# A change to a kernel

A Trainium2 kernel in raw Bass. Each change is traced through the code before it is run; then its result is given, and at the end why.

## The inputs

From the reference program:

~~~python
kernel_name = 'mk_lm_tower_d1_tok_ids1024_r4_afb59c'
~~~

The reference program's inputs, by name, type and shape:

~~~text
x: int32 [8, 512]
L0_tok_embeddings: float32 [8000, 256]
L0_attn_Wk: float32 [256, 256]
L0_attn_bk: float32 [256]
L0_attn_Wq: float32 [256, 256]
L0_attn_bq: float32 [256]
L0_attn_Wv: float32 [256, 256]
L0_attn_bv: float32 [256]
L0_attn_Wbeta: float32 [16, 256]
L0_attn_bbeta: float32 [16]
L0_attn_conv_k: float32 [256, 4]
L0_attn_conv_q: float32 [256, 4]
L0_attn_conv_v: float32 [256, 4]
L0_attn_rms_w: float32 [16]
L0_attn_Wout: float32 [256, 256]
L0_attn_bout: float32 [256]
L0_ffn_router_DE: float32 [256, 8]
L0_ffn_w_in_shared_FD: float32 [512, 256]
L0_ffn_w_out_shared_DF: float32 [256, 512]
L0_ffn_w_swiglu_FD: float32 [512, 256]
L0_ffn_w_in_eDF: float32 [8, 256, 512]
L0_ffn_w_swiglu_eDF: float32 [8, 256, 512]
L0_ffn_w_out_eFD: float32 [8, 512, 256]
~~~

## The kernel

This version passes the check below. Parts that the changes do not touch are left out, as marked.

~~~python
from contextlib import ExitStack
import numpy as np
import concourse.bass as bass
from concourse import mybir
P = 128
B, L, D = 8, 512, 256
H, DH = 16, 16
C = 32
TILES = L // P
NT = B * TILES
CH = P // C
KH = D // P
# ... lines 13 to 23 left out
WIDE = D + 4
AT_KK, AT_SCORES, AT_INVERSE, AT_BV, RECORD = 0, 2 * D, 2 * D + H * C, 2 * D + 2 * H * C, 3 * D + 2 * H * C
# ... lines 26 to 38 left out
    def wait(self, n=None):
        self.eng.wait_ge(self.sem, self.base + (self.n if n is None else n) + 1)
def consts():
# ... lines 42 to 50 left out
    add("ident", np.eye(P))
# ... lines 52 to 82 left out
    add("to_channels", back)
# ... lines 84 to 86 left out
def build(nc, ids, ids_lane, emb, wqkv, wbeta, wout, router, conv_w, qkv_b, bbeta, bout, rms, const, w_in, w_sw, w_out, out,
# ... lines 88 to 94 left out
    xn_dram = nc.dram_tensor("ffn_input_dram", [NT, P, D], F32, kind="Internal").ap()
    with ExitStack() as top:
        def sb(ctx, name, shape, dt=F32):
            return ctx.enter_context(nc.sbuf_tensor(name, shape, dt))
        def ps(ctx, name, shape):
            return ctx.enter_context(nc.psum_tensor(name, shape, F32))
        def sem(ctx, name):
            return ctx.enter_context(nc.semaphore(name))
        h = sb(top, "h", [P, NT, D])
# ... lines 104 to 110 left out
        def table(name):
            a, n = where[name]
            return cst[:, a:a + n] if a < KEPT else cst_early[:, a - KEPT:a - KEPT + n]
        ident = table("ident")
# ... lines 115 to 151 left out
        with ExitStack() as ctx:
            RING = 3
            h_in = sb(ctx, "h_in", [P, RING, TILES, D])
            bout_sb = sb(ctx, "bout_sb", [P, D])
            ids_sb = sb(ctx, "ids_sb", [P, 2, NT], I32)
            wqkv_sb = sb(ctx, "wqkv_sb", [P, KH, 3, D])
# ... lines 158 to 162 left out
            xhat = sb(ctx, "xhat", [P, TILES, D])
# ... lines 164 to 181 left out
            v_tok = sb(ctx, "v_tok", [P, TILES, D])
            bk = sb(ctx, "bk", [P, TILES, D])
            bv = sb(ctx, "bv", [P, TILES, D])
# ... lines 185 to 188 left out
            p_t = [ps(ctx, f"p_t{i}", [P, L]) for i in range(2)]
            p_p = [ps(ctx, f"p_p{i}", [P, L]) for i in range(2)]
            p_g = ps(ctx, "p_g", [P, 4, 2, 2, 2 * ROW])
# ... lines 192 to 219 left out
            to_heads = table("to_heads").rearrange("p (n r) -> p n r", r=32)
            to_channels = table("to_channels").rearrange("p (t n r) -> p t n r", t=TILES, r=P)
# ... lines 222 to 242 left out
            with nc.Block() as block:
                @block.sync
                def _(sp):
# ... lines 246 to 251 left out
                    sp.dma_start(out[NT], zero[:, 0, 0:D]).then_inc(s_slots, 16)
# ... lines 253 to 264 left out
                    for b in range(B):
# ... lines 266 to 271 left out
                        by_chunk(AT_KK, b, kk[:].rearrange("p t h w d -> p t (h w d)"), 2 * D)
                        for half in range(2):
# ... lines 274 to 277 left out
                            if half == 0:
                                sp.wait_ge(s_bv, b * 2 + 2)
                                by_chunk(AT_BV, b, bv, D)
# ... lines 281 to 293 left out
                def _(pool):
# ... lines 295 to 312 left out
                    pool.tensor_copy(zero[:, :, D:D + 1].bitcast(I32),
                                     table("no_token").unsqueeze(2)).then_inc(s_zero0, 1)
# ... lines 315 to 329 left out
                def _(pe):
                    def turn_x(b):
                        if b:
                            pe.wait_ge(s_vt, b * 2)
                        for k in range(KH):
                            for t in range(TILES):
                                pe.wait_ge(s_xhat, b * TILES + t + 1)
                                ins = pe.transpose(p_t[k][:, t * P:(t + 1) * P], xhat[:, t, k * P:(k + 1) * P], ident)
# ... lines 338 to 365 left out
                    def turn_v(b):
                        pe.wait_ge(s_cv, b * 6 + 6)
                        for u in range(2):
                            for s in range(4):
                                t, k = 2 * u + s // 2, s % 2
                                ins = pe.transpose(p_t[u][:, s * P:(s + 1) * P], cv[:, 2, k, t * P:(t + 1) * P], ident)
                            ins.then_inc(s_vtr, 1)
                    def spread_norms(b):
                        pe.wait_ge(s_rn, b + 1)
                        for n in range(4):
                            if n >= 2:
                                pe.wait_ge(s_nrm, b * 4 + n - 1)
                            for t in range(TILES):
                                ins = pe.matmul(p_n[(n + 1) % 2][:, t * P:(t + 1) * P], to_channels[:, t, n, :], rnorm[:],
                                                start=True, stop=True)
                            ins.then_inc(s_nb, 1)
                    def turn_k(b):
                        pe.wait_ge(s_nrm, b * 4 + 2)
                        pe.wait_ge(s_raw, b * 6 + 6)
                        for u in range(2):
                            for s in range(4):
                                t, k = 2 * u + s // 2, s % 2
                                ins = pe.transpose(p_p[u][:, s * P:(s + 1) * P], kT[:, k, t * P:(t + 1) * P], ident)
                            ins.then_inc(s_ktr, 1)
                    def turn_beta_k(b):
                        for u in range(2):
# ... lines 392 to 394 left out
                            for s in range(4):
                                t, k = 2 * u + s // 2, s % 2
                                ins = pe.transpose(p_p[u][:, s * P:(s + 1) * P], bk[:, t, k * P:(k + 1) * P], ident)
# ... lines 398 to 433 left out
                def _(act):
                    def root_of_variance(b):
                        cols = slice(b * TILES, (b + 1) * TILES)
                        act.wait_ge(s_var, TILES * (b + 1))
                        act.activation(std[:, cols], mv[:, cols, 1], ACT.Sqrt, bias=table("ln_eps")).then_inc(s_std, 1)
# ... lines 439 to 441 left out
                    for b in range(B):
                        for k in range(KH):
                            act.wait_ge(s_xtr, b * KH + k + 1)
                            act.copy(xT[:, k, :], p_t[k][:]).then_inc(s_xT, 1)
# ... lines 446 to 471 left out
                        for k in range(KH):
                            for e in range(2):
                                act.activation(kqM[:, k, 0, e, :], kT[:, k, :], ACT.Copy,
                                               scale=table("parity")[:, e:e + 1]).then_inc(s_km, 1)
                        act.wait_ge(s_nrm, b * 4 + 4)
                        for k in range(KH):
                            for e in range(2):
                                act.activation(kqM[:, k, 1, e, :], qT[:, k, :], ACT.Copy,
                                               scale=table("parity")[:, e:e + 1]).then_inc(s_qm, 1)
                        if b:
                            act.wait_ge(s_st, b * STORES)
                        for u in range(2):
                            act.wait_ge(s_ktr, b * 2 + u + 1)
                            act.copy(kk[:, 2 * u:2 * u + 2, :, 0, :].rearrange("p t h d -> p (t h) d"),
                                     p_p[u][:].rearrange("p (x d) -> p x d", d=DH)).then_inc(s_kt, 1)
                            for t in range(2 * u, 2 * u + 2):
                                act.activation(kk[:, t, :, 1, :], p_p[u][:, (t % 2) * D:(t % 2 + 1) * D].rearrange("p (h d) -> p h d", d=DH),
                                               ACT.Copy, scale=table("tri_before")[:, t:t + 1]).then_inc(s_ktri, 1)
# ... lines 490 to 495 left out
                def _(dve):
# ... lines 497 to 559 left out
                    for b in range(B):
# ... lines 561 to 570 left out
                        dve.wait_ge(s_norm, b + 1)
                        link.did(dve.tensor_scalar(norm[:], norm[:], 1e-6, None, ALU.add))
                        link.wait()
                        dve.reciprocal(rnorm[:], norm[:]).then_inc(s_rn, 1)
                        dve.wait_ge(s_eta, b + 1)
                        dve.tensor_scalar(eta[:], th[:], 0.5, 0.5, ALU.mult, ALU.add).then_inc(s_etas, 1)
                        dve.tensor_scalar(neta[:], th[:], -0.5, -0.5, ALU.mult, ALU.add).then_inc(s_etas, 1)
                        solve(b - 1, 0, 4)
                        dve.wait_ge(s_etas, 2 * b + 2)
                        if b:
                            dve.wait_ge(s_st, b * STORES)
                        for u in range(2):
                            beta_v(b, u)
                            solve(b - 1, 4 + u, 5 + u)
                        for n in range(4):
                            dst = (kT, qT)[n // KH]
                            dve.wait_ge(s_nb, b * 4 + n + 1)
                            dve.tensor_tensor(dst[:, n % KH, :], cv[:, n // KH, n % KH, :], p_n[(n + 1) % 2],
                                              ALU.mult).then_inc(s_nrm, 1)
                            solve(b - 1, 6 + n, 7 + n)
                        if b + 1 < B:
                            inverse_std(b + 1)
                        solve(b - 1, 10, 12)
                        for t in range(TILES):
                            if b + 1 < B:
                                center(b + 1, t)
                            solve(b - 1, 12 + t, 13 + t)
                        solve(b - 1, 16, 22)
                        if b:
                            dve.wait_ge(s_ngst, 64 * b)
                        for half in range(2):
                            dve.wait_ge(s_gram, b * 2 + half + 1)
                            for t in range(2 * half, 2 * half + 2):
                                x = 22 + 18 * half + 2 * (t % 2)
                                dve.tensor_tensor(ng[:, t].rearrange("p (n g) (e j) -> p n g e j", g=4, e=2),
                                                  p_g[:, :, t % 2, :, 0:ROW].rearrange("p g n (e j) -> p n g e j", e=2),
                                                  neta[:, t, :].rearrange("p (n g e) -> p n g e", g=4, e=2).unsqueeze(4).to_broadcast(
                                                      [P, 2, 4, 2, C]), ALU.mult).then_inc(s_ng, 1)
                                solve(b - 1, x, x + 1)
                                dve.tensor_tensor(sT[:, t].rearrange("p (n g) x -> p n g x", g=4),
                                                  p_g[:, :, t % 2, :, ROW:].rearrange("p g n x -> p n g x"),
                                                  table("average")[:, t * ROW:(t + 1) * ROW].unsqueeze(1).unsqueeze(1).to_broadcast(
                                                      [P, 2, 4, ROW]), ALU.mult).then_inc(s_sT, 1)
                                solve(b - 1, x + 1, x + 2)
                            if half == 0:
                                for u in range(2):
                                    beta_k(b, u)
                                    solve(b - 1, 26 + 7 * u, 33 + 7 * u)
        with ExitStack() as ctx:
            def pair_of(name, shape):
                return [sb(ctx, f"{name}{q}", shape) for q in range(2)]
            wout_in = sb(ctx, "wout_in", [P, KH, D])
            wout_sb = sb(ctx, "wout_sb", [P, KH, D])
            router_sb = sb(ctx, "router_sb", [P, KH, E])
            rms_sb = sb(ctx, "rms_sb", [P, 1])
            RING = 3
            record = [sb(ctx, f"record{i}", [P, RECORD]) for i in range(RING)]
            kk = [r[:, AT_KK:AT_SCORES].rearrange("p (h d) -> p h d", h=H) for r in record]
            sT = [r[:, AT_SCORES:AT_INVERSE].rearrange("p (h i) -> p h i", h=H) for r in record]
            xT = [r[:, AT_INVERSE:AT_BV].rearrange("p (h i) -> p h i", h=H) for r in record]
            bv = [r[:, AT_BV:RECORD] for r in record]
            nk = pair_of("nk", [P, GROUP, HQ, P])
            qq = pair_of("qq", [P, GROUP, HQ, P])
            rho = pair_of("rho", [P, D])
            u = pair_of("u", [P, D])
            state = pair_of("state", [P, GROUP, HQ, 4 * DH])
            osq = pair_of("osq", [P, D])
            o_sum = pair_of("o_sum", [P, H])
            o_rms = pair_of("o_rms", [P, H])
            o_scale = pair_of("o_scale", [P, H])
            o_n = pair_of("o_n", [P, D])
            oT = pair_of("oT", [P, KH, P])
            stats = pair_of("stats_b", [P, 6])
            mv = pair_of("mv_b", [P, 2])
            rstd = pair_of("rstd_b", [P, 1])
            std = pair_of("std_b", [P, 1])
            xn = pair_of("xn", [P, D])
            xnT = pair_of("xnT", [P, KH, P])
            score = pair_of("score", [P, E])
            best = pair_of("best", [P, 8])
# ... lines 651 to 659 stand in the diff
            s_weights, s_zeroed = sem(ctx, "b_weights"), sem(ctx, "b_nk_zeroed")
            s_wout = sem(ctx, "b_wout_scaled")
            s_rec = [sem(ctx, f"b_record_loaded{i}") for i in range(RING)]
            s_qq, s_nk, s_xn_out, s_xnT_out = (
                [sem(ctx, f"b_{n}{i}") for i in range(2)] for n in ("q_loaded", "k_loaded", "xn_stored", "xnT_stored"))
            S = {n: sem(ctx, "b_" + n) for n in (
                "q_scaled", "r_summed", "rho_ready", "u_summed", "u_ready", "w_summed", "state_ready", "o_summed",
                "o_squared", "o_sum_ready", "o_rms_ready", "var_ready", "std_ready", "o_ready", "o_turned", "oT_ready", "out_projected", "h_ready", "xn_ready", "xn_turned", "xnT_ready",
                "scored", "score_copied", "chain")}
            def chunk(s):
                return s % NC_BATCH
            def states(s):
                return s // NC_BATCH * (NC_BATCH - 1) + min(chunk(s) + 1, NC_BATCH - 1)
            def reads(s):
                return s // NC_BATCH * (NC_BATCH - 1) + chunk(s)
            def lane(n):
                return slice(n * C, (n + 1) * C)
            with nc.Block() as block:
                @block.sync
                def _(sp):
                    for dst, src in ((wout_in[:], wout), (router_sb[:], router), (rms_sb[:], rms)):
                        sp.dma_start(dst, src).then_inc(s_weights, 16)
                    def load_kq(n):
                        if n >= 2:
                            sp.wait_ge(S["o_summed"], TILES * (n - 1))
                        i = n % 2
                        for f in range(4):
                            sp.dma_start(nk[i][C * f:C * f + DH], kT_dram[n // TILES, n % TILES, f * DH:(f + 1) * DH]).then_inc(s_nk[i], 16)
                        for f in range(4):
                            for half in range(2):
                                sp.dma_start(qq[i][C * f + DH * half:C * f + DH * half + DH],
                                             qT_dram[n // TILES, n % TILES, f * DH:(f + 1) * DH]).then_inc(s_qq[i], 16)
                    def load_record(s):
                        if s >= RING:
                            sp.wait_ge(S["o_summed"], s - RING + 1)
                        b = s // NC_BATCH * GROUP
                        sp.dma_start(record[s % RING][:], step_dram[chunk(s), b:b + GROUP].rearrange("b i x -> (b i) x")
                                     ).then_inc(s_rec[s % RING], 16)
                    sp.wait_ge(s_xst, 16 * HP * (B - 2))
                    for s in range(NT):
                        if s == 6:
                            store_inverse(sp, B - 2)
                        if s == 12:
                            store_inverse(sp, B - 1)
                        if s == NC_BATCH:
                            sp.wait_ge(s_xst, 16 * HP * B)
                        load_record(s)
                        if s == 0:
                            sp.wait_ge(s_zeroed, 2)
                            load_kq(0)
                        if s % TILES == TILES - 1 and s + 1 < NT:
                            load_kq(s // TILES + 1)
                @block.gpsimd
                def _(pool):
                    for i in range(2):
                        pool.memset(nk[i][:], 0.0).then_inc(s_zeroed, 1)
                    for n in range(NT // TILES):
                        t = n % TILES
                        for b in range(GROUP):
                            pool.wait_ge(s_qq[n % 2], 16 * 8 * (n // 2 + 1))
                            pool.tensor_tensor(qq[n % 2][:, b], qq[n % 2][:, b],
                                               table("q_scale")[:, t * P:(t + 1) * P].unsqueeze(1).to_broadcast([P, HQ, P]),
# ... lines 722 to 727 stand in the diff
                        n4 = s // TILES
                        pe.wait_ge(s_nk[n4 % 2], 16 * 4 * (n4 // 2 + 1))
                        pe.wait_ge(S["state_ready"], 2 * states(s - 1))
                        if s >= 3:
                            pe.wait_ge(S["xnT_ready"], s - 2)
                        tok = slice(s % TILES * C, s % TILES * C + C)
                        for n in range(HQ):
                            for b in range(GROUP):
                                ins = pe.matmul(p_rf[lane(b), n * 4 * DH:(n + 1) * 4 * DH], nk[n4 % 2][:, b, n, tok],
                                                state[s % 2][:, b, n, :], start=(n == 0), stop=True, skip_group_check=True)
# ... lines 738 to 747 stand in the diff
                                ins = pe.matmul(p_u[lane(b), hd * DH:(hd + 1) * DH], xT[s % RING][lane(b), hd, :],
                                                src[lane(b), hd * DH:(hd + 1) * DH], start=(hd == 0), stop=True, skip_group_check=True)
                        ins.then_inc(S["u_summed"], 1)
                    def read_q(s):
                        if s:
                            pe.wait_ge(S["o_ready"], s)
                        if chunk(s) == 0:
                            return
                        n4 = s // TILES
                        pe.wait_ge(S["q_scaled"], GROUP * (n4 + 1))
                        tok = slice(s % TILES * C, s % TILES * C + C)
                        for n in range(HQ):
                            for b in range(GROUP):
                                pe.matmul(p_o[lane(b), n * 4 * DH:(n + 1) * 4 * DH], qq[n4 % 2][:, b, n, tok],
                                          state[s % 2][:, b, n, :], start=(n == 0), stop=False, skip_group_check=True)
                    def grow(s):
                        if chunk(s) == NC_BATCH - 1:
                            return
                        pe.wait_ge(S["u_ready"], s + 1)
                        if s:
                            pe.wait_ge(S["state_ready"], 2 * states(s - 1))
                        for n in range(HQ):
                            for b in range(GROUP):
                                ins = pe.matmul(p_w[:, b, n * 4 * DH:(n + 1) * 4 * DH],
                                                kk[s % RING][lane(b), 4 * n:4 * n + 4, :].rearrange("p h d -> p (h d)"),
                                                u[s % 2][lane(b), n * 4 * DH:(n + 1) * 4 * DH],
                                                start=(chunk(s) == 0 and n == 0), stop=False, skip_group_check=True)
                        ins.then_inc(S["w_summed"], 1)
                    def inside(s):
                        pe.wait_ge(S["u_ready"], s + 1)
                        for hd in range(H):
                            for b in range(GROUP):
                                ins = pe.matmul(p_o[lane(b), hd * DH:(hd + 1) * DH], sT[s % RING][lane(b), hd, :],
                                                u[s % 2][lane(b), hd * DH:(hd + 1) * DH],
                                                start=(chunk(s) == 0 and hd == 0), stop=True, skip_group_check=True)
                        ins.then_inc(S["o_summed"], 1)
                    def turn_o(s):
                        pe.wait_ge(S["o_ready"], s + 1)
                        if s >= 3:
                            pe.wait_ge(S["score_copied"], s - 2)
                        for k in range(KH):
                            ins = pe.transpose(p_x[:, k, :], o_n[s % 2][:, k * P:(k + 1) * P], ident)
                        ins.then_inc(S["o_turned"], 1)
                    def project(s):
                        pe.wait_ge(S["oT_ready"], s + 1)
                        pe.wait_ge(s_wout, KH)
                        for k in range(KH):
                            ins = pe.matmul(p_xf, oT[s % 2][:, k, :], wout_sb[:, k, :], start=(k == 0), stop=(k == KH - 1))
                        ins.then_inc(S["out_projected"], 1)
                    def turn_xn(s):
                        pe.wait_ge(S["xn_ready"], s + 1)
                        pe.wait_ge(S["rho_ready"], reads(min(s + 2, NT - 1)))
                        if s:
                            pe.wait_ge(S["xnT_ready"], s)
                        for k in range(KH):
                            ins = pe.transpose(p_r[:, k, :], xn[s % 2][:, k * P:(k + 1) * P], ident)
                        ins.then_inc(S["xn_turned"], 1)
                    def route(s):
                        pe.wait_ge(S["xnT_ready"], s + 1)
                        pe.wait_ge(S["h_ready"], min(s + 3, NT))
                        if s:
                            pe.wait_ge(S["score_copied"], s)
                        for k in range(KH):
                            ins = pe.matmul(p_xf[:, 0:E], xnT[s % 2][:, k, :], router_sb[:, k, :], start=(k == 0), stop=(k == KH - 1))
                        ins.then_inc(S["scored"], 1)
                    pe.wait_ge(s_weights, 16 * 3)
# ... lines 814 to 829 stand in the diff
                            project(s - 1)
                @block.scalar
                def _(act):
                    def u_out(s):
# ... lines 834 to 840 stand in the diff
                            act.wait_ge(S["out_projected"], s - 1)
                        act.copy(oT[s % 2][:], p_x[:]).then_inc(S["oT_ready"], 1)
                    def square(s):
                        act.wait_ge(S["o_summed"], s + 1)
                        if s >= 2:
                            act.wait_ge(S["o_ready"], s - 1)
                        act.activation(osq[s % 2][:], p_o[:], ACT.Square).then_inc(S["o_squared"], 1)
                    def head_sqrt(s):
                        i = s % 2
                        act.wait_ge(S["o_sum_ready"], s + 1)
                        if s >= 2:
                            act.wait_ge(S["o_ready"], s - 1)
                        act.activation(o_rms[i][:], o_sum[i][:], ACT.Sqrt, bias=table("rms_eps"), scale=1.0 / DH
                                       ).then_inc(S["o_rms_ready"], 1)
                    def row_sqrt(s):
                        i = s % 2
                        act.wait_ge(S["var_ready"], s + 1)
                        if s >= 2:
                            act.wait_ge(S["xn_ready"], s - 1)
                        act.activation(std[i][:], mv[i][:, 1:2], ACT.Sqrt, bias=table("ln_eps")).then_inc(S["std_ready"], 1)
                    def store_xn(s):
                        act.wait_ge(S["xn_ready"], s + 1)
                        act.dma_start(xn_dram[s], xn[s % 2][:]).then_inc(s_xn_out[s % 2], 16)
                    def xnT_out(s):
                        act.wait_ge(S["xn_turned"], s + 1)
# ... lines 866 to 872 stand in the diff
                                      ).then_inc(s_xnT_out[s % 2], 16)
                    for s in range(NT + 2):
                        if s < NT:
                            u_out(s)
                        if 1 <= s <= NT:
                            oT_out(s - 1)
                        if s < NT:
                            square(s)
                        if s >= 2:
                            xnT_out(s - 2)
                        if s < NT:
                            head_sqrt(s)
                        if 1 <= s <= NT:
                            row_sqrt(s - 1)
                        if s >= 2:
                            store_xn(s - 2)
                        if s >= 3:
                            store_xnT(s - 3)
                    store_xnT(NT - 1)
                    for i in range(2):
                        act.wait_ge(s_xn_out[i], 16 * (NT // 2))
                        act.wait_ge(s_xnT_out[i], 16 * (NT // 2))
                @block.vector
                def _(dve):
                    link = Chain(dve, S["chain"], -1)
                    dve.wait_ge(s_weights, 16 * 3)
                    for k in range(KH):
                        dve.tensor_scalar(wout_sb[:, k, :], wout_in[:, k, :], rms_sb[:, 0:1], None, ALU.mult).then_inc(s_wout, 1)
                    def rho_out(s):
                        if chunk(s) == 0:
                            return
                        dve.wait_ge(S["r_summed"], reads(s))
                        dve.wait_ge(s_rec[s % RING], 16 * (s // RING + 1))
                        if s >= 2:
                            dve.wait_ge(S["u_summed"], s - 1)
                        dve.tensor_tensor(rho[s % 2][:], p_rf, bv[s % RING], ALU.add).then_inc(S["rho_ready"], 1)
                    def state_out(s):
                        if chunk(s) == NC_BATCH - 1:
                            return
                        dve.wait_ge(S["w_summed"], states(s))
                        for n in range(0, GROUP, 2):
                            dve.tensor_tensor(state[(s + 1) % 2][:, n:n + 2].rearrange("p b n x -> p b (n x)").rearrange(
                                                  "p b (n x) -> p b n x", n=HQ),
                                              p_w[:, n:n + 2, 0:D].rearrange("p b (n x) -> p b n x", n=HQ),
                                              table("own_head").unsqueeze(1).unsqueeze(1).to_broadcast([P, 2, HQ, 4 * DH]),
                                              ALU.mult).then_inc(S["state_ready"], 1)
                    def head_sum(s):
                        i = s % 2
                        dve.wait_ge(S["o_squared"], s + 1)
                        if s >= 2:
                            dve.wait_ge(S["o_rms_ready"], s - 1)
                        dve.tensor_reduce(o_sum[i][:], osq[i][:].rearrange("p (h d) -> p h d", d=DH), AX, ALU.add
                                          ).then_inc(S["o_sum_ready"], 1)
                    def head_norm(s):
                        i = s % 2
                        dve.wait_ge(S["o_rms_ready"], s + 1)
                        link.did(dve.reciprocal(o_scale[i][:], o_rms[i][:]))
                        link.wait()
                        if s >= 2:
                            dve.wait_ge(S["o_turned"], s - 1)
                        dve.tensor_tensor(o_n[i][:].rearrange("p (h d) -> p h d", d=DH), p_o[:].rearrange("p (h d) -> p h d", d=DH),
                                          o_scale[i][:].unsqueeze(2).to_broadcast([P, H, DH]), ALU.mult).then_inc(S["o_ready"], 1)
                    def residual(s):
                        i = s % 2
                        dve.wait_ge(S["out_projected"], s + 1)
                        dve.tensor_tensor(h[:, s, :], p_xf, h[:, s, :], ALU.add).then_inc(S["h_ready"], 1)
                        dve.wait_ge(S["h_ready"], s + 1)
                        link.did(dve.bn_stats(stats[i][:], h[:, s, :]))
                        link.wait()
                        if s >= 2:
                            dve.wait_ge(S["xn_ready"], s - 1)
                        dve.bn_aggr(mv[i][:], stats[i][:]).then_inc(S["var_ready"], 1)
                    def norm(s):
                        i = s % 2
                        dve.wait_ge(S["std_ready"], s + 1)
                        link.did(dve.reciprocal(rstd[i][:], std[i][:]))
                        link.wait()
                        if s >= 2:
                            dve.wait_ge(s_xn_out[i], 16 * (s // 2))
                            dve.wait_ge(S["xn_turned"], s - 1)
                        dve.tensor_scalar(xn[i][:], h[:, s, :], mv[i][:, 0:1], rstd[i][:, 0:1], ALU.subtract, ALU.mult
                                          ).then_inc(S["xn_ready"], 1)
                    def gate(s):
# ... lines 956 to 965 left out
                        for k in range(TOP):
                            link.did(dve.tensor_scalar(picks[:, s, k, :], table("experts"), best_f[i][:, k:k + 1], None, ALU.is_equal))
# ... lines 968 to 995 left out
        with ExitStack() as ctx:
# ... lines 997 to 1001 left out
            wo = sb(ctx, "wo", [P, E + 1, FK, D])
            xnT = [sb(ctx, f"xnT_c{i}", [P, KH, L]) for i in range(2)]
            x_rows = [sb(ctx, f"x_rows{i}", [P, 2, D]) for i in range(3)]
# ... lines 1005 to 1010 left out
            y_sb = [sb(ctx, f"y_sb{i}", [P, D]) for i in range(2)]
# ... lines 1012 to 1026 left out
            p_m = [ps(ctx, f"p_m{i}", [P, F]) for i in range(2)]
            p_s = [ps(ctx, f"p_s{i}", [P, F]) for i in range(2)]
            p_y = [ps(ctx, f"p_y{i}", [P, 2, D]) for i in range(2)]
            p_h = ps(ctx, "p_h", [P, FK, P])
            p_x = ps(ctx, "p_x", [P, KH, P])
# ... lines 1032 to 1044 left out
            with nc.Block() as block:
                @block.sync
                def _(sp):
# ... lines 1048 to 1052 left out
                    def load_xnT(b):
                        if b >= 2:
                            sp.wait_ge(S["sw_summed"], FK * (b - 1))
                        sp.dma_start(xnT[b % 2][:], xnT_dram[b]).then_inc(s_xnT[b % 2], 16)
# ... lines 1057 to 1082 left out
                def _(pe):
                    p_c = p_h[:].rearrange("p f t -> p (f t)").rearrange("p (n x) -> p n x", n=2)
                    pe.wait_ge(S["counted"], 1)
                    for n, what in enumerate(("before", "ones")):
                        ins = pe.matmul(p_c[:, n, :], table(what), count[:].rearrange("p t e -> p (t e)"), start=(n == 0),
                                        stop=True, skip_group_check=True)
                    ins.then_inc(S["summed"], 1)
                    def shared_up(b, f):
# ... lines 1091 to 1096 left out
                        for k in range(KH):
                            ins = pe.matmul(p_m[n % 2][:], wi[:, SHARED, k, cols], xnT[b % 2][:, k, :],
# ... lines 1099 to 1102 left out
                        for k in range(KH):
                            ins = pe.matmul(p_s[n % 2][:], ws[:, SHARED, k, cols], xnT[b % 2][:, k, :],
                                            start=(k == 0), stop=(k == KH - 1))
                        ins.then_inc(S["sw_summed"], 1)
                    def shared_down(b):
                        if b:
                            pe.wait_ge(S["y_out"], 2 * b)
                        for f in range(FK):
                            if f in (0, FK - 1):
                                pe.wait_ge(S["hid_ready"], b * FK + (FK - 1 if f == 0 else FK))
                            for t in range(TILES):
                                ins = pe.matmul(p_y[t // 2][:, t % 2, :], hid_all[:, f, t * P:(t + 1) * P], wo[:, SHARED, f, :],
                                                start=(f == 0 and t % 2 == 0), stop=(f == FK - 1), skip_group_check=True)
                                if f == FK - 1 and t % 2:
                                    ins.then_inc(S["y_summed"], 1)
                    def turn_x(s):
# ... lines 1119 to 1121 left out
                        for k in range(KH):
                            ins = pe.transpose(p_x[:, k, :], x_in[s % X_IN][:, k * P:(k + 1) * P], ident)
# ... lines 1124 to 1137 left out
                    def turn_hid(s):
# ... lines 1139 to 1141 left out
                        for f in range(FK):
                            ins = pe.transpose(p_h[:, f, :], hid[s % 2][:, f * P:(f + 1) * P], ident)
# ... lines 1144 to 1177 left out
                def _(act):
# ... lines 1179 to 1185 left out
                    def scale_rows(t):
# ... lines 1187 to 1190 left out
                        for k in range(TOP):
                            act.activation(rows[q][:, k, 0:D], x_rows[j % 3][:, t % 2, :], ACT.Copy,
                                           scale=gate[:, t, k:k + 1]).then_inc(S["rows_ready"], 1)
                    def xT_out(s):
                        act.wait_ge(S["x_turned"], s + 1)
                        act.copy(xT[s % 2][:], p_x[:]).then_inc(S["xT_ready"], 1)
                    def hidT_out(s):
                        act.wait_ge(S["hid_turned"], s + 1)
                        act.copy(hidT[s % 2], p_h[:].rearrange("p f t -> p (f t)")).then_inc(S["hidT_ready"], 1)
# ... lines 1200 to 1222 left out
                def _(dve):
# ... lines 1224 to 1229 left out
                    for e in range(E):
                        link.did(dve.tensor_tensor_scan(upto[:, e, :], total[:, :, e], table("zeros_nt"), 0.0, ALU.add, ALU.add))
# ... lines 1232 to 1238 left out
                    link.did(dve.tensor_tensor_scan(end[:], padded[:], table("zeros_nt")[:, 0:E], 0.0, ALU.add, ALU.add))
# ... lines 1240 to 1254 left out
                    link.did(dve.tensor_tensor(past[:], table("slot").unsqueeze(2).to_broadcast([P, SLOTS, E]),
# ... lines 1256 to 1290 left out
                def _(pool):
                    pool.wait_ge(S["routed"], 1)
                    for t in range(NT):
# ... lines 1294 to 1296 left out
                        pool.tensor_copy(rows[q][:, :, D:WIDE].bitcast(I32),
                                         table("token")[:, t:t + 1].unsqueeze(1).to_broadcast([P, TOP, WIDE - D])).then_inc(S["ids_set"], 1)
# ... lines 1299 to 1305 left out
                    for s in range(SLOTS):
# ... lines 1307 to 1310 left out
                        pool.indirect_dma_start(token_rows, bass.IndirectOffsetOnAxis(x_in[s % X_IN][:, D:D + 1].bitcast(U32), 0),
# ... lines 1312 to 1315 left out
def kernel(**inputs):
# ... lines 1317 to 1322 left out
    arrays = {
# ... lines 1324 to 1334 left out
        "bout": np.broadcast_to(x[a + "bout"], (P, D)),
# ... lines 1336 to 1345 left out
    out = nc.dram_tensor("out_h", [NT + 1, P, D], F32, kind="ExternalOutput").ap()
    build(nc, *args, out, where)
    r = _run(nc, [{f"in_{n}": v for n, v in arrays.items()}], core_ids=[0])
    return r.results[0]["out_h"][:NT].reshape(B, L, D)
~~~

## The check

Each version is built for the chip and then run in the instruction-level simulator with its race detector on. The run must end, and the outputs must be finite and agree with the reference within bounds. A version can fail by a data race, a semaphore race, a deadlock, NaN or inf, wrong values, a read of memory that it has not written, or a refusal by the build. The simulator fills memory that was never written with NaN and refuses most reads of bytes that still belong to an earlier tile.

## Change 1, to the kernel above

~~~diff
--- before.py
+++ after.py
@@ -651,9 +651,11 @@
             best_at = [a[:].bitcast(U32) for a in pair_of("best_at", [P, 8])]
             best_f = pair_of("best_f", [P, TOP])
             p_w = ps(ctx, "p_w", [P, GROUP, 2 * D])
-            p_r = ps(ctx, "p_r", [P, KH, P])
-            p_rf = p_r[:].rearrange("p k l -> p (k l)")
-            p_u = ps(ctx, "p_u", [P, D])
+            p_r2 = ps(ctx, "p_r", [P, 2, KH, P])
+            p_r = p_r2[:, 0]
+            p_rf = p_r.rearrange("p k l -> p (k l)")
+            p_u2 = ps(ctx, "p_u", [P, 2, D])
+            p_u = p_u2[:, 0]
             p_o = ps(ctx, "p_o", [P, D])
             p_x = ps(ctx, "p_turn", [P, KH, P])
             p_xf = p_x[:].rearrange("p k l -> p (k l)")
@@ -722,6 +724,9 @@
                                                ALU.mult).then_inc(S["q_scaled"], 1)
                 @block.tensor
                 def _(pe):
+                    def keep_clock(free):
+                        pe.matmul(free, ident, table("to_channels")[:, 0:D], start=True, stop=True, skip_group_check=True)
+                    free_r, free_u = p_r2[:, 1].rearrange("p k l -> p (k l)"), p_u2[:, 1]
                     def read_k(s):
                         if chunk(s) == 0:
                             return
@@ -738,10 +743,12 @@
                         ins.then_inc(S["r_summed"], 1)
                     def apply(s):
                         pe.wait_ge(s_rec[s % RING], 16 * (s // RING + 1))
+                        if s:
+                            pe.wait_ge(S["u_ready"], s)
+                        keep_clock(free_u)
+                        keep_clock(free_u)
                         if chunk(s):
                             pe.wait_ge(S["rho_ready"], reads(s))
-                        if s:
-                            pe.wait_ge(S["u_ready"], s)
                         src = rho[s % 2] if chunk(s) else bv[s % RING]
                         for hd in range(H):
                             for b in range(GROUP):
@@ -814,16 +821,21 @@
                     for s in range(NT + 4):
                         if s < NT:
                             read_k(s)
+                            read_q(s)
                         if s >= 4:
                             route(s - 4)
                         if s < NT:
                             apply(s)
-                            read_q(s)
-                            grow(s)
                         if 1 <= s <= NT:
                             turn_o(s - 1)
                         if s < NT:
+                            keep_clock(free_r)
+                            keep_clock(free_r)
+                            grow(s)
+                            keep_clock(free_r)
+                            keep_clock(free_r)
                             inside(s)
+                            keep_clock(free_r)
                         if 2 <= s < NT + 2:
                             turn_xn(s - 2)
                         if 1 <= s <= NT:
@@ -834,7 +846,7 @@
                         act.wait_ge(S["u_summed"], s + 1)
                         if s >= 2:
                             act.wait_ge(S["o_summed"], s - 1)
-                        act.copy(u[s % 2][:], p_u[:]).then_inc(S["u_ready"], 1)
+                        act.copy(u[s % 2][:], p_u).then_inc(S["u_ready"], 1)
                     def oT_out(s):
                         act.wait_ge(S["o_turned"], s + 1)
                         if s >= 2:
@@ -866,7 +878,7 @@
                         if s >= 2:
                             act.wait_ge(s_xnT_out[s % 2], 16 * (s // 2))
                             act.wait_ge(S["scored"], s - 1)
-                        act.copy(xnT[s % 2][:], p_r[:]).then_inc(S["xnT_ready"], 1)
+                        act.copy(xnT[s % 2][:], p_r).then_inc(S["xnT_ready"], 1)
                     def store_xnT(s):
                         act.wait_ge(S["xnT_ready"], s + 1)
                         act.dma_start(xnT_dram[s // TILES, :, :, s % TILES * P:(s % TILES + 1) * P], xnT[s % 2][:]
~~~

### Trace

1. The diff, hunk by hunk.
- Hunk 1: `p_r` becomes half 0 of `p_r2` [P, 2, KH, P], and `p_u` half 0 of `p_u2` [P, 2, D].
- Hunk 2: adds `keep_clock(free)`, a matmul with `start=True`, no wait and no increment. It adds `free_r` and `free_u`, the second halves.
- Hunk 3: `apply` waits on `u_ready` first, issues two `keep_clock(free_u)`, then waits on `rho_ready`.
- Hunk 4: `read_q(s)` moves ahead of `route` and `apply`. `grow(s)` moves behind `turn_o(s - 1)`. Five `keep_clock(free_r)` stand around `grow` and `inside`.
- Hunks 5 and 6: `p_u[:]` becomes `p_u`, `p_r[:]` becomes `p_r` in the ScalarE copies.

2. Space and operands. `p_r2` is 2·2·128·4 = 2048 bytes per partition and `p_u2` is 2·256·4 = 2048 bytes, one bank each. `p_w` is GROUP·512·4 bytes. `lane(b)` of 32 partitions over P gives GROUP = 4, so 8192 bytes. With `p_o` and `p_x` at 1024 bytes each, the sum is 8192 + 2048 + 2048 + 1024 + 1024 = 14336 bytes, and at a whole bank per tensor 4 + 1 + 1 + 1 + 1 = 8 banks, 16384 bytes. Both fit. `free_r` and `free_u` are 256 fp32 columns, in the same bank as `p_r` and `p_u`. `ident` is [128, 128] in SBUF and the moving operand is [128, 256] in SBUF, so the shapes are legal.

3. The rule that applies. The Trainium skill, page "PSUM — Partial Sum Buffer", states that a TensorE write and a ScalarE or VectorE read in the same bank and quadrant collide even at disjoint columns. It also states that a first matmul clears the written-bits of the whole bank on the quadrants it writes. `keep_clock` writes all 128 partitions, so it touches all four quadrants.

4. Who writes the moving operand? `table(name)` returns `cst` if `a < KEPT`, otherwise `cst_early`. The value of KEPT, the offset of `to_channels` and the lifetime of `cst_early` are in lines left out.

5. Constants. NT = 32. The load of `record` covers GROUP = 4 batches, so NC_BATCH = 32 / 2 = 16 chunks of 32 tokens. Then `reads(s)` = 0, 1, 2 for s = 0, 1, 2, `reads(16)` = 15 and `reads(31)` = 30. `states(0)` = 1.

6. Does `keep_clock(free_u)` meet a reader of the `p_u` bank? The only reader is `act.copy(u[s % 2][:], p_u).then_inc(S["u_ready"], 1)`. In `apply(s)` the line `pe.wait_ge(S["u_ready"], s)` precedes both dummies, so `u_out(s - 1)` is complete. `u_out(s)` waits `u_summed >= s + 1`, posted by the last matmul of `apply(s)`. The Trainium skill, page "TensorE: Matmul & The Clock Gate", states that matmuls start and end in program order, so the dummies end before that increment. At s = 0 no reader exists yet; at s = 31 the wait is for 31. The cleared bits do no harm, since `start=(hd == 0)` opens the group afterwards. This bank stays ordered.

7. Does moving `read_q` deadlock? `read_q(s)` waits `o_ready >= s`, posted by `head_norm(s - 1)`, which needs `o_rms_ready >= s`, that is `head_sqrt(s - 1)`. In ScalarE trip s - 1 the instructions before it need `u_summed >= s`, `o_turned >= s - 1`, `o_summed >= s` and `xn_turned >= s - 2`, all posted in TensorE trip s - 1. `xnT_out(s - 3)` also needs `scored >= s - 4`, from `route(s - 5)` in trip s - 1. The ScalarE side has no cycle. The VectorE loop order is in lines left out. The state that `read_q` reads is covered by `pe.wait_ge(S["state_ready"], 2 * states(s - 1))` in `read_k(s)` directly before it.

8. Does moving `grow` behind `turn_o` break anything? `grow` keeps `u_ready >= s + 1` and `state_ready >= 2 * states(s - 1)`. `turn_o(s - 1)` waits `o_ready >= s`, already met in `read_q(s)`. `inside(s)` still follows `grow(s)`, so `o_summed` still releases `record` after `kk` is read. The `p_o` group runs from `read_q` to `inside` with no start on that bank in between.

9. Does `keep_clock(free_r)` meet VectorE's read of `p_rf`? The reader is `dve.tensor_tensor(rho[s % 2][:], p_rf, ...).then_inc(S["rho_ready"], 1)`. `apply(s)` waits `rho_ready >= reads(s)` before the dummies of trip s: 1 at s = 1, 30 at s = 31. At s = 16 there is no wait, but the last read was `rho_out(15)`, awaited in trip 15. The next read waits on `r_summed` from `read_k(s + 1)`, a later matmul. That wait closes this pair.

10. Does it meet ScalarE's read of `p_r`? The reader is `act.copy(xnT[s % 2][:], p_r).then_inc(S["xnT_ready"], 1)` in `xnT_out(j)`, released by `xn_turned >= j + 1` from `turn_xn(j)` in trip j + 2.
- Trip 2: `turn_xn(0)` follows the dummies and releases `xnT_out(0)`.
- Trip 3: `read_k(3)` waits `xnT_ready >= s - 2 = 1`, so `xnT_out(0)` is done before the dummies.
- Trip 8: the wait is for 6, and `turn_xn(5)` was the last transpose. Ordered.
- Trip 16: `chunk(16) == 0`, so `read_k` returns before `pe.wait_ge(S["xnT_ready"], s - 2)`. The pending reader is `xnT_out(13)`, which posts 14. On `xnT_ready`, `route(12)` waits only for 13.
- Trip 31: the wait is for 29, and `turn_xn(28)` was last. Ordered.
Trip 16 is open so far.

11. Does another wait in trip 16 cover `xnT_out(13)`? The ScalarE loop runs `if s >= 2: xnT_out(s - 2)` and then `head_sqrt(s)`, so `xnT_out(13)` is in ScalarE trip 15 ahead of `head_sqrt(15)`. `read_q(16)` waits `o_ready >= 16` before its early return, and that follows `head_sqrt(15)` through `o_rms_ready >= 16`. The Trainium skill, page "PSUM — Partial Sum Buffer", gives ScalarE's queue as strict FIFO and says an increment attached to an engine instruction fires on its completion. The copy's read of the bank therefore lies before that increment in the engine's in-order stream. The chain is `xnT_out(13)`, `head_sqrt(15)`, `head_norm(15)`, `read_q(16)`, dummies. It rests on ScalarE's order, not on a wait for `xnT_ready` 14 itself.

12. Written-bits on the `p_r` bank. `read_k` opens with `start=(n == 0)` per quadrant and no dummy falls inside it. The transposes of `turn_xn` have no `start` argument and write columns 0 to 255. In trip 3 those columns were written by `read_k(3)`, and the dummies then clear the bits while leaving the data, so overwrite is the outcome under either flag. `rho_out` has read the data by then (step 9). Nothing reads `free_r` or `free_u`, so the values are unchanged.

13. Weighing. No printed line gives a fault that is certain. The riskiest new access is `keep_clock(free_r)` in trip 16 against `xnT_out(13)`, closed by `pe.wait_ge(S["o_ready"], s)` through ScalarE's order. The source of `to_channels` (step 4) and the VectorE order (step 7) are unseen and carry no verdict. The forecast is a pass, with those points as the remaining risk.

Verdict before the run: it passes the check (chance of passing: 57 in 100).

### Result

The version passed the check.

## Why change 1 passed

A near version failed with a data race:

~~~text
PsumBankConflict: PSUM bank conflict (core 0): PE WRITE(p_r) and the earlier DVE READ(p_r) both use PSUM bank 4, partitions 0-31, and nothing orders them: the earlier instruction is DVE instruction #853 and engine PE is only synchronized with DVE instructions through #852.
Prior Instruction I-12589 : DVE TensorTensor wait:S[b_record_loaded1]>=16 out=[dt.float32@rho1_set:[[256, 128], [1, 256]]] in=[dt.float32@p_r_set:[[512, 128], [1, 256]], dt.float32@record1_set+1536:[[1792, 128], [1, 256]]] op=AluOpType.add  update:S[b_rho_ready]++1
[cut]
~~~

From that version to this one (the hunks that bear on the fault; one other is left out):

~~~diff
--- before.py
+++ after.py
@@ -652,8 +652,9 @@
             best_f = pair_of("best_f", [P, TOP])
             p_w = ps(ctx, "p_w", [P, GROUP, 2 * D])
-            p_rw = ps(ctx, "p_r", [P, 2, KH, P])
-            p_r = p_rw[:, 0]
+            p_r2 = ps(ctx, "p_r", [P, 2, KH, P])
+            p_r = p_r2[:, 0]
             p_rf = p_r.rearrange("p k l -> p (k l)")
-            p_u = ps(ctx, "p_u", [P, D])
+            p_u2 = ps(ctx, "p_u", [P, 2, D])
+            p_u = p_u2[:, 0]
             p_o = ps(ctx, "p_o", [P, D])
             p_x = ps(ctx, "p_turn", [P, KH, P])
@@ -724,7 +725,7 @@
                 @block.tensor
                 def _(pe):
-                    def keep_clock():
-                        pe.matmul(p_rw[:, 1].rearrange("p k l -> p (k l)"), ident, table("to_channels")[:, 0:D], start=True, stop=True,
-                                  skip_group_check=True)
+                    def keep_clock(free):
+                        pe.matmul(free, ident, table("to_channels")[:, 0:D], start=True, stop=True, skip_group_check=True)
+                    free_r, free_u = p_r2[:, 1].rearrange("p k l -> p (k l)"), p_u2[:, 1]
                     def read_k(s):
                         if chunk(s) == 0:
@@ -743,8 +744,10 @@
                     def apply(s):
                         pe.wait_ge(s_rec[s % RING], 16 * (s // RING + 1))
+                        if s:
+                            pe.wait_ge(S["u_ready"], s)
+                        keep_clock(free_u)
+                        keep_clock(free_u)
                         if chunk(s):
                             pe.wait_ge(S["rho_ready"], reads(s))
-                        if s:
-                            pe.wait_ge(S["u_ready"], s)
                         src = rho[s % 2] if chunk(s) else bv[s % RING]
                         for hd in range(H):
@@ -823,18 +826,15 @@
                             route(s - 4)
                         if s < NT:
-                            keep_clock()
-                            keep_clock()
                             apply(s)
-                            keep_clock()
                         if 1 <= s <= NT:
                             turn_o(s - 1)
                         if s < NT:
-                            keep_clock()
-                            keep_clock()
+                            keep_clock(free_r)
+                            keep_clock(free_r)
                             grow(s)
-                            keep_clock()
-                            keep_clock()
+                            keep_clock(free_r)
+                            keep_clock(free_r)
                             inside(s)
-                            keep_clock()
+                            keep_clock(free_r)
                         if 2 <= s < NT + 2:
                             turn_xn(s - 2)
~~~

The risk is the dummy matmul writing the upper half of a bank whose lower half another engine reads. Step 3 gives the deciding rule: a TensorE write and another engine's read in one bank and quadrant collide, even at disjoint columns.

The near version issued `keep_clock()` twice into the upper half of `p_r` before `apply(s)`. In trip 1, `read_k(1)` posts `r_summed`, releasing VectorE's read of `p_rf` in `rho_out(1)`. The dummies then ran ahead of `pe.wait_ge(S["rho_ready"], reads(s))`. The message names that read: a DVE TensorTensor from `p_r` into `rho1`, waiting `b_record_loaded1>=16`, which is 16·(1 // 3 + 1). The message is cut before the PE instruction. Between `read_k(1)` and that wait the only TensorE writes to the `p_r` bank are these two dummies.

The passing version sends those two dummies to `free_u`, behind `pe.wait_ge(S["u_ready"], s)`, so `u_out(s - 1)` has finished reading that bank. Every `keep_clock(free_r)` now follows `apply(s)` and its `rho_ready` wait, which is skipped only where `chunk(s) == 0` and `rho_out(s)` reads nothing.

The other reader, `xnT_out`, is covered by `pe.wait_ge(S["xnT_ready"], s - 2)` in `read_k`. In trip 16, where `read_k` returns early, the cover is `pe.wait_ge(S["o_ready"], s)`. The pass settles nothing about the chip (not run).

The trace in hindsight. Step 9 decided it: the `rho_ready` wait in `apply(s)` precedes every `keep_clock(free_r)`, the order the near version lacked. Step 6 closed the `p_u` bank. Step 13 ranked trip 16 against `xnT_out(13)` as the riskiest access; the near run points to `rho_out`, though step 11 was still needed. Steps 4 and 7 rested on left-out lines, and step 5 inferred NC_BATCH = 16. The pass settles, for the simulator, that `to_channels` is written and readable there, that the VectorE order has no cycle, and that the race detector accepts the chain of step 11.

To carry over. When a dummy matmul is aimed at the unused half of a PSUM bank, list every ScalarE and VectorE read of that bank and check that the dummy follows a TensorE wait covering the last released read, including trips where an early return skips the usual wait.
